# A change to a kernel

A Trainium2 kernel in Tile. Each change is traced through the code before it is run; then its result is given, and at the end why.

## The kernel

This version passes the check below.

~~~python
import math
from contextlib import ExitStack
import concourse.bass as bass
import concourse.tile as tile
from concourse import mybir
from concourse.masks import make_identity
from concourse._compat import with_exitstack
FP = mybir.dt.float32
AF = mybir.ActivationFunctionType
ALU = mybir.AluOpType
AX = mybir.AxisListType
P = 128
LN_EPS = 1e-5
MASKED = -1e9
UNIT = -MASKED
@with_exitstack
def kernel_body(
    ctx: ExitStack,
    tc: tile.TileContext,
    x: bass.AP,
    enc: bass.AP,
    mask: bass.AP,
    wq_w: bass.AP,
    wq_b: bass.AP,
    wk_w: bass.AP,
    wk_b: bass.AP,
    wv_w: bass.AP,
    wv_b: bass.AP,
    wo_w: bass.AP,
    wo_b: bass.AP,
    wf_re: bass.AP,
    wf_im: bass.AP,
    ffn_b: bass.AP,
    dft_cos: bass.AP,
    dft_sin: bass.AP,
    out: bass.AP,
):
    nc = tc.nc
    B, S, D = x.shape
    K = enc.shape[1]
    DH = 32
    H = D // DH
    NC = D // P
    NR = P // DH
    HH = H // 2
    TG = 4
    GQ = TG * P
    assert K == P and S % GQ == 0 and NC == 4 and NR == 4
    SCALE = 1.0 / math.sqrt(DH)
    const = ctx.enter_context(tc.tile_pool(name="const", bufs=1))
    big = ctx.enter_context(tc.tile_pool(name="big", bufs=1))
    work = ctx.enter_context(tc.tile_pool(name="work", bufs=2))
    small = ctx.enter_context(tc.tile_pool(name="small", bufs=4))
    ps_sc = ctx.enter_context(
        tc.tile_pool(name="ps_sc", bufs=2, space=bass.MemoryType.PSUM)
    )
    ps_tp = ctx.enter_context(
        tc.tile_pool(name="ps_tp", bufs=2, space=bass.MemoryType.PSUM)
    )
    ps_mm = ctx.enter_context(
        tc.tile_pool(name="ps_mm", bufs=2, space=bass.MemoryType.PSUM)
    )
    HD = D // 2
    HC = NC // 2
    def big_tile(tag, bufs, name):
        return big.tile([P, NC, D], FP, tag=tag, bufs=bufs, name=name)
    def chunks(rows):
        return rows.rearrange("(c p) n -> p c n", p=P)
    def const_tile(shape, name):
        return const.tile(shape, FP, tag=name, name=name)
    ident = const_tile([P, P], "ident")
    make_identity(nc, ident)
    ctx.enter_context(tc.manual_schedule())
    flip = const_tile([P, P], "flip")
    nc.vector.tensor_copy(flip, ident[:, P - 1 :: -1])
    power = const_tile([P, TG], "power")
    nc.vector.memset(power, -0.5)
    ngroups = B * S // GQ
    last = ngroups - 1
    def place(i):
        return divmod(i * GQ, S)
    rows, groups, masks = {}, {}, {}
    def load_rows(i):
        b, q0 = place(i)
        rows[i] = []
        for t in range(TG):
            xt = work.tile([P, D], FP, tag="rows", bufs=TG, name=f"rows_{i}_{t}")
            nc.sync.dma_start(xt, x[b, q0 + t * P : q0 + (t + 1) * P, :])
            rows[i].append(xt)
    def load_residual(i):
        b, q0 = place(i)
        xs = groups[i] = big_tile("x", 2, f"x_{i}")
        for t in range(TG):
            nc.sync.dma_start(xs[:, t, :], x[b, q0 + t * P : q0 + (t + 1) * P, :])
    def load_mask(i):
        b, q0 = place(i)
        mt = masks[i] = work.tile([P, TG, K], FP, tag="mask", name=f"mask_{i}")
        nc.sync.dma_start(
            mt, mask[b, 0, q0 : q0 + GQ, :].rearrange("(t p) k -> p t k", p=P)
        )
    bk = const_tile([P, NC], "bk")
    nc.scalar.dma_start(bk, wk_b.rearrange("(c p) -> p c", p=P))
    bq = const_tile([P, NC], "bq")
    nc.scalar.dma_start(bq, wq_b.rearrange("(c p) -> p c", p=P))
    wk = big_tile("qT", 2, "wk")
    wv = big_tile("qT", 2, "wv")
    wq = const_tile([P, NC, D], "wq")
    enc_sb = []
    for b in range(B):
        e = work.tile([P, D], FP, tag="norm", bufs=3, name=f"enc_{b}")
        nc.sync.dma_start(e, enc[b])
        enc_sb.append(e)
    nc.scalar.dma_start(wk, chunks(wk_w))
    load_rows(0)
    nc.scalar.dma_start(wq, chunks(wq_w))
    load_mask(0)
    nc.sync.dma_start(wv, chunks(wv_w))
    bv = const_tile([P, D], "bv")
    nc.sync.dma_start(bv, wv_b.partition_broadcast(P))
    wr = big_tile("x", 2, "wr")
    wi = big_tile("x", 2, "wi")
    row0 = work.tile([1, 2, D], FP, tag="w", bufs=5, name="row0")
    load_rows(1)
    nc.sync.dma_start(wr[:, :HC, :], chunks(wf_re[1 : HD + 1, :]))
    nc.sync.dma_start(wr[:, HC:, :], chunks(wf_re[HD:, :]))
    nc.sync.dma_start(row0[:, 0, :], wf_re[0:1, :])
    nc.sync.dma_start(row0[:, 1, :], wf_im[0:1, :])
    nc.sync.dma_start(wi[:, :HC, :], chunks(wf_im[1 : HD + 1, :]))
    nc.sync.dma_start(wi[:, HC:, :], chunks(wf_im[HD:, :]))
    dft = big_tile("pt", 6, "dft")
    nc.sync.dma_start(dft[:, :HC, :], chunks(dft_cos[HD:, :]))
    nc.sync.dma_start(dft[:, HC:, :], chunks(dft_sin[HD:, :]))
    wo = const_tile([P, NC, D], "wo")
    nc.sync.dma_start(wo, chunks(wo_w))
    bo = const_tile([P, D], "bo")
    nc.sync.dma_start(bo, wo_b.partition_broadcast(P))
    bf = const_tile([P, D], "bf")
    nc.sync.dma_start(bf, ffn_b.partition_broadcast(P))
    def transpose_rows(dst, src, name, eng):
        ps = ps_tp.tile([P, NC, P], FP, tag="tp", name=f"tp_{name}")
        for c in range(NC):
            nc.tensor.transpose(ps[:, c, :], src[:, c * P : (c + 1) * P], ident)
        if eng is nc.scalar:
            nc.scalar.copy(dst, ps)
        else:
            eng.tensor_copy(dst, ps)
    def chain(name, lhs, rhs, width=D):
        ps = ps_mm.tile([P, D], FP, tag="mm", name=name)
        for c in range(NC):
            nc.tensor.matmul(
                ps[:, :width], lhs(c), rhs(c), start=(c == 0), stop=(c == NC - 1)
            )
        return ps[:, :width]
    def statistics(xt, mv, name):
        st = small.tile([P, 6], FP, tag="st", name=f"st_{name}")
        nc.vector.bn_stats(st, xt)
        nc.vector.bn_aggr(mv, st)
    def inverse_deviations(rstd, var):
        nc.gpsimd.tensor_scalar(rstd, var, LN_EPS, None, ALU.add)
        nc.gpsimd.tensor_tensor(rstd, rstd, power[:, : rstd.shape[1]], ALU.pow)
    def normalize(dst, src, mv, rstd):
        nc.vector.tensor_scalar(
            dst, src, mv[:, 0:1], rstd, ALU.subtract, ALU.mult
        )
    rels, stats, xnTs, qTs = {}, {}, {}, {}
    def relative(i):
        rels[i] = []
        for t in range(TG):
            d = work.tile([P, D], FP, tag="rel", bufs=4, name=f"rel_{i}_{t}")
            xt = rows[i][t]
            nc.gpsimd.tensor_scalar(d, xt, xt[:, 0:1], None, ALU.subtract)
            rels[i].append(d)
    def query_statistics(i, first, end):
        if first == 0:
            mv = small.tile([P, TG, 2], FP, tag="mv", name=f"mv_{i}")
            rstd = small.tile([P, TG], FP, tag="rstd", name=f"rstd_{i}")
            stats[i] = mv, rstd
        mv, rstd = stats[i]
        for t in range(first, end):
            statistics(rels[i][t], mv[:, t, :], f"a{i}_{t}")
        if end == TG:
            inverse_deviations(rstd, mv[:, :, 1])
    def query_norm(i, t):
        mv, rstd = stats[i]
        normalize(rels[i][t], rels[i][t], mv[:, t, :], rstd[:, t : t + 1])
    def query_transposes(i, t):
        if t == 0:
            xnTs[i] = big_tile("xnT", 1, f"xnT_{i}")
        transpose_rows(
            xnTs[i][:, :, t * P : (t + 1) * P], rels[i][t], f"a{i}_{t}", nc.scalar
        )
    class Queries:
        def __init__(self, i, g):
            self.i, self.g = i, g
        def pe(self):
            i, g = self.i, self.g
            if g == 0:
                qTs[i] = big_tile("qT", 2, f"qT_{i}")
            self.ps = chain(
                f"q_{i}_{g}",
                lambda c: wq[:, c, g * P : (g + 1) * P],
                lambda c: xnTs[i][:, c, :],
            )
        def evict(self):
            nc.scalar.activation(
                qTs[self.i][:, self.g, :],
                self.ps,
                AF.Identity,
                bias=bq[:, self.g : self.g + 1],
            )
        on_vector = False
    weights = {}
    def scores(i, t):
        b = place(i)[0]
        sc = [
            ps_sc.tile([P, 2, NC, K], FP, tag="sc", name=f"sc_{i}_{t}_{hf}")
            for hf in range(2)
        ]
        for g in range(NC):
            for r in range(NR):
                rows = slice(r * DH, (r + 1) * DH)
                nc.tensor.matmul(
                    sc[r // 2][:, r % 2, g, :],
                    qTs[i][rows, g, t * P : (t + 1) * P],
                    kT[rows, g, b * K : (b + 1) * K],
                    start=True,
                    stop=True,
                )
        return sc
    class Softmax:
        def __init__(self, i, t, hf, sc):
            self.n = f"{i}_{t}_{hf}"
            self.sc = sc
            self.mrow = masks[i][:, t, :].unsqueeze(1).to_broadcast([P, HH, K])
        def masked(self):
            self.w = work.tile([P, HH, K], FP, tag="w", bufs=5, name=f"w_{self.n}")
            nc.vector.tensor_tensor(
                self.w, self.sc.rearrange("p r g k -> p (r g) k"), self.mrow, ALU.mult
            )
        def maxima(self):
            w = self.w
            nc.vector.scalar_tensor_tensor(w, w, 0.0, w, ALU.is_equal, ALU.subtract)
            self.nmax = small.tile([P, HH], FP, tag="nmax", name=f"nmax_{self.n}")
            nc.vector.tensor_reduce(self.nmax, w, AX.X, ALU.min)
            nc.vector.tensor_scalar(self.nmax, self.nmax, UNIT, None, ALU.mult)
        def exponentials(self):
            w = self.w
            self.den = small.tile([P, HH], FP, tag="den", name=f"den_{self.n}")
            for h in range(HH):
                nc.scalar.activation(
                    w[:, h, :],
                    w[:, h, :],
                    AF.Exp,
                    bias=self.nmax[:, h : h + 1],
                    scale=-UNIT,
                    accum_out=self.den[:, h : h + 1],
                )
        def divided(self):
            w = self.w
            rden = small.tile([P, HH], FP, tag="rden", name=f"rden_{self.n}")
            nc.vector.reciprocal(rden, self.den)
            nc.gpsimd.tensor_tensor(
                w, w, rden.unsqueeze(2).to_broadcast([P, HH, K]), ALU.mult
            )
    pts = {}
    def transposed_weights(i, t, first, end):
        if t == 0 and first == 0:
            pts[i] = [big_tile("pt", 6, f"pt_{i}_{g}") for g in range(NC)]
        ws = weights[i, t]
        for g in range(first, end):
            ps = ps_tp.tile([P, NR, P], FP, tag="tp", name=f"tpw_{i}_{t}_{g}")
            for r in range(NR):
                nc.tensor.transpose(
                    ps[:, r, :], ws[r // 2].w[:, (r % 2) * NC + g, :], ident
                )
            nc.scalar.copy(pts[i][g][:, :, t * P : (t + 1) * P], ps)
    cTs = {}
    def context(i, first, end):
        b = place(i)[0]
        if first == 0:
            cTs[i] = big_tile("cT", 1, f"cT_{i}")
        cT = cTs[i]
        for g in range(first, end):
            ps = ps_mm.tile([P, GQ], FP, tag="mm", name=f"c_{i}_{g}")
            for r in range(NR):
                h = g * NR + r
                nc.tensor.matmul(
                    ps[r * DH : (r + 1) * DH, :],
                    v[:, b, h * DH : (h + 1) * DH],
                    pts[i][g][:, r, :],
                    start=True,
                    stop=True,
                )
            nc.scalar.copy(cT[:, g, :], ps)
    def output_bias(i):
        xs = groups[i]
        for t in range(TG):
            nc.gpsimd.tensor_tensor(xs[:, t, :], xs[:, t, :], bo, ALU.add)
    fstats = {}
    class Project:
        def __init__(self, i, t):
            self.i, self.t = i, t
        def pe(self):
            i, t = self.i, self.t
            self.ps = chain(
                f"o_{i}_{t}",
                lambda c: cTs[i][:, c, t * P : (t + 1) * P],
                lambda c: wo[:, c, :],
            )
        def evict(self):
            xt = groups[self.i][:, self.t, :]
            nc.vector.tensor_tensor(xt, self.ps, xt, ALU.add)
        on_vector = True
    def ffn_statistics(i, t):
        n = f"f{i}_{t}"
        mv = small.tile([P, 2], FP, tag="mvf", name=f"mv_{n}")
        rstd = small.tile([P, 1], FP, tag="rstdf", name=f"rstd_{n}")
        statistics(groups[i][:, t, :], mv, n)
        inverse_deviations(rstd, mv[:, 1:2])
        fstats[i, t] = mv, rstd
    norms, nTs = {}, {}
    def ffn_norm(i, t):
        xt = groups[i][:, t, :]
        mv, rstd = fstats.pop((i, t))
        n = work.tile([P, D], FP, tag="norm", bufs=3, name=f"norm_f{i}_{t}")
        normalize(n, xt, mv, rstd)
        nc.gpsimd.tensor_tensor(xt, xt, bf, ALU.add)
        norms[i, t] = n
    def ffn_transposes(i, t):
        nTs[i, t] = work.tile([P, NC, P], FP, tag="nT", name=f"nT_{i}_{t}")
        transpose_rows(nTs[i, t], norms.pop((i, t)), f"f{i}_{t}", nc.scalar)
    class Ffn:
        def __init__(self, i, t):
            self.i, self.t = i, t
        def pe(self):
            nT = nTs.pop((self.i, self.t))
            self.ps = chain(
                f"y_{self.i}_{self.t}",
                lambda c: nT[:, c, :],
                lambda c: m_ffn[:, c, :],
            )
        def evict(self):
            b, q0 = place(self.i)
            xt = groups[self.i][:, self.t, :]
            nc.vector.tensor_tensor(xt, self.ps, xt, ALU.add)
            nc.sync.dma_start(
                out[b, q0 + self.t * P : q0 + (self.t + 1) * P, :], xt
            )
        on_vector = True
    encT = work.tile([P, NC, B * K], FP, tag="w", bufs=5, name="encT")
    kT = const_tile([P, NC, B * K], "kT")
    v = const_tile([P, B, D], "v")
    def keys():
        for b in range(B):
            transpose_rows(
                encT[:, :, b * K : (b + 1) * K], enc_sb[b], f"enc_{b}", nc.scalar
            )
        for g in range(NC):
            ps = chain(
                f"k_{g}",
                lambda c: wk[:, c, g * P : (g + 1) * P],
                lambda c: encT[:, c, :],
                B * K,
            )
            nc.vector.tensor_scalar(
                kT[:, g, :], ps, bk[:, g : g + 1], SCALE / UNIT, ALU.add, ALU.mult
            )
    class Values:
        def __init__(self, b):
            self.b = b
        def pe(self):
            self.ps = chain(
                f"v_{self.b}",
                lambda c: encT[:, c, self.b * K : (self.b + 1) * K],
                lambda c: wv[:, c, :],
            )
        def evict(self):
            nc.vector.tensor_tensor(v[:, self.b, :], self.ps, bv, ALU.add)
        on_vector = True
    m_ffn = const_tile([P, NC, D], "m_ffn")
    half = big_tile("pt", 6, "half")
    cols = big.tile([P, 4, HC, HD], FP, tag="cT", bufs=1, name="cols")
    class FoldRows:
        def __init__(self, name, t, other, sign, c):
            self.name, self.t, self.other, self.sign = name, t, other, sign
            self.c = c
        def pe(self):
            t, c = self.t, self.c
            self.low = ps_mm.tile([P, D], FP, tag="mm", name=f"low_{self.name}_{c}")
            nc.tensor.matmul(
                self.low, flip, t[:, HC - 1 - c, :], start=True, stop=True
            )
        def evict(self):
            t, c = self.t, self.c
            total, high = t[:, HC - 1 - c, :], t[:, HC + c, :]
            nc.vector.tensor_tensor(total, self.low, high, ALU.add)
            if c == 0:
                nc.vector.tensor_copy(total[0:1, :], high[0:1, :])
            nc.vector.tensor_tensor(high, high, self.low, ALU.subtract)
            if c == 0:
                nc.vector.tensor_scalar(
                    high[0:1, :], row0[:, self.other, :], self.sign, None, ALU.mult
                )
        on_vector = True
    def fold_columns():
        nc.vector.memset(dft[0:1, HC, :], 1.0)
        up, down = slice(HD + 1, D), slice(HD - 1, 0, -1)
        rp, rm, ip, im = wr[:, :HC, :], wr[:, HC:, :], wi[:, :HC, :], wi[:, HC:, :]
        for k, (x1, x2, op, first) in enumerate(
            (
                (rp[:, :, up], rp[:, :, down], ALU.add, rp[:, :, HD : HD + 1]),
                (im[:, :, up], im[:, :, down], ALU.add, im[:, :, HD : HD + 1]),
                (ip[:, :, down], ip[:, :, up], ALU.subtract, rp[:, :, 0:1]),
                (rm[:, :, up], rm[:, :, down], ALU.subtract, im[:, :, 0:1]),
            )
        ):
            nc.vector.tensor_tensor(cols[:, k, :, 1:], x1, x2, op)
            nc.vector.tensor_copy(cols[:, k, :, 0:1], first)
    class Half:
        def __init__(self, what, g):
            self.what, self.g = what, g
        def pe(self):
            what, g = self.what, self.g
            self.ps = chain(
                f"half_{what}_{g}",
                lambda i: cols[
                    :,
                    2 * what + i // HC,
                    HC - 1 - i if i < HC else i - HC,
                    g * P : (g + 1) * P,
                ],
                lambda i: dft[:, i, :],
            )
        def evict(self):
            nc.scalar.copy(half[:, self.what * HC + self.g, :], self.ps)
        on_vector = False
    class FfnMatrix:
        def __init__(self, g):
            self.g = g
        def pe(self):
            g = self.g
            self.ps = chain(
                f"m_{g}",
                lambda i: half[:, i, g * P : (g + 1) * P],
                lambda i: dft[:, i, :],
            )
        def evict(self):
            nc.scalar.mul(m_ffn[:, self.g, :], self.ps, 1.0 / D)
        on_vector = False
    carried = []
    def run(job):
        job.pe()
        job.evict()
    def call(work):
        for f, *args in work:
            f(*args)
    def slot(i, t, chains, turned=None, early=(), pool=(), on_a=(), on_b=(), on_c=(), end=()):
        first, second, third = chains
        sc = scores(i, t)
        halves = weights[i, t] = [Softmax(i, t, hf, sc[hf]) for hf in range(2)]
        halves[0].masked()
        while carried:
            carried.pop(0).evict()
        call(pool)
        call(early)
        halves[0].maxima()
        def start(job):
            if job:
                job.pe()
                if not job.on_vector:
                    job.evict()
        def finish(job):
            if job and job.on_vector:
                job.evict()
        start(first)
        if turned:
            transposed_weights(*turned, 0, NC // 2)
        halves[0].exponentials()
        halves[1].masked()
        finish(first)
        call(on_a)
        halves[1].maxima()
        start(second)
        if turned:
            transposed_weights(*turned, NC // 2, NC)
        halves[1].exponentials()
        halves[0].divided()
        finish(second)
        call(on_b)
        if third:
            third.pe()
            if end:
                third.evict()
            else:
                carried.append(third)
        call(end)
        halves[1].divided()
        call(on_c)
    relative(0)
    query_statistics(0, 0, TG)
    keys()
    for t in range(TG):
        query_norm(0, t)
        query_transposes(0, t)
    for g in range(NC):
        run(Queries(0, g))
    relative(1)
    query_statistics(1, 0, TG)
    for t in range(TG):
        query_norm(1, t)
    folds = [
        FoldRows(name, w, other, sign, c)
        for name, w, other, sign in (("wr", wr, 1, -1.0), ("wi", wi, 0, 1.0))
        for c in range(HC)
    ]
    halves_of = [Half(what, g) for what in range(2) for g in range(HC)]
    m = [FfnMatrix(g) for g in range(NC)]
    none = [None] * TG
    for i in range(ngroups):
        p, pp, n, nn = i - 1, i - 2, i + 1, i + 2
        has_n, has_nn = n <= last, nn <= last
        q = [Queries(n, g) for g in range(NC)] if has_n else none
        q_nn = Queries(nn, 0) if has_nn else None
        o = [Project(p, t) for t in range(TG)] if p >= 0 else none
        f_pp = [Ffn(pp, t) for t in range(TG)] if pp >= 0 else none
        f_p = Ffn(p, 0) if p >= 0 else None
        if i == 0:
            first, second = [Values(0), Values(1), q[0]], [q[1], q[2], q[3]]
            third, fourth = halves_of[:3], [halves_of[3], m[0], q_nn]
        else:
            if i == 1:
                first, second = [m[1], m[2], q[1]], [q[2], q[3], m[3]]
            else:
                first, second = [f_pp[1], f_pp[2], q[1]], [q[2], q[3], f_pp[3]]
            third, fourth = o[:3], [o[3], f_p, q_nn]
        def ahead(*work):
            return list(work) if has_nn else []
        def behind(*work):
            return list(work) if p >= 0 else []
        def before(*work):
            return list(work) if pp >= 0 else []
        call(ahead((load_rows, nn)))
        if has_n:
            load_mask(n)
        call(before((load_residual, p)))
        slot(
            i,
            0,
            first,
            turned=(p, TG - 1) if p >= 0 else None,
            early=(
                [(query_transposes, n, t) for t in range(TG)]
                if i == 0
                else before((ffn_transposes, pp, 1), (ffn_transposes, pp, 2))
            ),
            pool=ahead((relative, nn)),
            on_b=before((ffn_norm, pp, 3)) + ahead((query_statistics, nn, 0, 2)),
            end=behind((context, p, 0, 2)),
        )
        slot(
            i,
            1,
            second,
            turned=(i, 0),
            early=behind((context, p, 2, NC)) + before((ffn_transposes, pp, 3)),
            pool=behind((output_bias, p)) if p > 0 else [],
            on_b=ahead((query_statistics, nn, 2, TG)),
            on_c=ahead((query_norm, nn, 0), (query_norm, nn, 1)),
            end=[(run, job) for job in folds] + [(fold_columns,)] if i == 0 else [],
        )
        if i == 0:
            load_residual(0)
        slot(
            i,
            2,
            third,
            turned=(i, 1),
            early=ahead((query_transposes, nn, 0), (query_transposes, nn, 1)),
            pool=behind((output_bias, p)) if p == 0 else [],
            on_b=behind((ffn_statistics, p, 0))
            + ahead((query_norm, nn, 2), (query_norm, nn, 3)),
            on_c=behind((ffn_statistics, p, 1), (ffn_norm, p, 0)),
        )
        slot(
            i,
            3,
            fourth,
            turned=(i, 2),
            early=ahead((query_transposes, nn, 2), (query_transposes, nn, 3))
            + behind((ffn_transposes, p, 0)),
            on_a=behind((ffn_statistics, p, 2)),
            on_b=behind((ffn_statistics, p, 3), (ffn_norm, p, 1)),
            on_c=behind((ffn_norm, p, 2)),
        )
    while carried:
        carried.pop(0).evict()
    p = last - 1
    load_residual(last)
    f = [Ffn(p, t) for t in range(TG)]
    ffn_transposes(p, 1)
    ffn_transposes(p, 2)
    run(f[1])
    ffn_norm(p, 3)
    run(f[2])
    ffn_transposes(p, 3)
    output_bias(last)
    run(f[3])
    transposed_weights(last, TG - 1, 0, NC)
    context(last, 0, NC)
    o = [Project(last, t) for t in range(TG)]
    f = [Ffn(last, t) for t in range(TG)]
    for t in range(2):
        run(o[t])
        ffn_statistics(last, t)
        ffn_norm(last, t)
    for t in range(TG):
        ffn_transposes(last, t)
        if t + 2 < TG:
            run(o[t + 2])
            ffn_statistics(last, t + 2)
            ffn_norm(last, t + 2)
        run(f[t])
_INS = [
    "x",
    "ctx_1024",
    "mask_Bx1xSxS2_fk0",
    "L0_xattn_wq_w",
    "L0_xattn_wq_b",
    "L0_xattn_wk_w",
    "L0_xattn_wk_b",
    "L0_xattn_wv_w",
    "L0_xattn_wv_b",
    "L0_xattn_wo_w",
    "L0_xattn_wo_b",
    "L0_ffn_w_freq_real",
    "L0_ffn_w_freq_imag",
    "L0_ffn_bias",
]
def kernel(**inputs):
    import numpy as np
    import concourse.bacc as bacc
    from concourse.bass_utils import run_bass_kernel_spmd
    arrays = {f"in_{n}_dram": np.ascontiguousarray(inputs[n]) for n in _INS}
    d = arrays["in_x_dram"].shape[-1]
    turn = np.arange(d)
    angle = 2.0 * np.pi * (np.outer(turn, turn) % d) / d
    arrays["dft_cos_dram"] = np.cos(angle).astype(np.float32)
    arrays["dft_sin_dram"] = np.sin(angle).astype(np.float32)
    nc = bacc.Bacc("TRN2", target_bir_lowering=False, num_devices=1)
    args = [
        nc.dram_tensor(n, a.shape, mybir.dt.from_np(a.dtype), kind="ExternalInput").ap()
        for n, a in arrays.items()
    ]
    shape = arrays["in_x_dram"].shape
    args.append(nc.dram_tensor("out_0_dram", shape, FP, kind="ExternalOutput").ap())
    with tile.TileContext(nc) as tc:
        kernel_body(tc, *args)
    r = run_bass_kernel_spmd(nc, [arrays], core_ids=[0])
    return r.results[0]["out_0_dram"]
~~~

## The check

Each version is built for the chip and then run in the instruction-level simulator with its race detector on. The run must end, and the outputs must be finite and agree with the reference within bounds. A version can fail by a data race, a semaphore race, a deadlock, NaN or inf, wrong values, a read of memory that it has not written, or a refusal by the build. The simulator fills memory that was never written with NaN and refuses most reads of bytes that still belong to an earlier tile. Tile gives a tile its slot at its first write; tiles of one tag take their slots in the order in which the code first writes them, while other ready work may be reordered; a deadlock over slots is found when the kernel is built. The race detector takes semaphore waits and drains, with what follows from them, as order. Queue order serves between TensorE's matmuls and transposes, except in the row-tile case below; on another engine it does not order a compute instruction's write after an earlier compute instruction's read, whatever the distance. It also counts as data races, when nothing orders them, two engines on one PSUM bank and 32-partition quadrant, reads included; two matmuls from different row tiles of one tiling mode into one bank and quadrant; and two Pool instructions in which different Q7 cores both read or both write the same 16 partitions, the cores being counted from each operand's start partition. A wait on an engine's compute instruction covers its earlier compute instructions. Most reads of SBUF or PSUM bytes last written under another tensor's name are refused, padding included.

## Change 1, to the kernel above

~~~diff
--- before.py
+++ after.py
@@ -114,19 +114,19 @@
     load_rows(0)
     nc.scalar.dma_start(wq, chunks(wq_w))
     load_mask(0)
+    wr = big_tile("x", 2, "wr")
+    wi = big_tile("x", 2, "wi")
+    row0 = work.tile([1, 2, D], FP, tag="w", bufs=5, name="row0")
+    nc.sync.dma_start(row0[:, 0, :], wf_re[0:1, :])
+    nc.sync.dma_start(row0[:, 1, :], wf_im[0:1, :])
+    nc.sync.dma_start(wr[:, :HC, :], chunks(wf_re[1 : HD + 1, :]))
+    nc.sync.dma_start(wr[:, HC:, :], chunks(wf_re[HD:, :]))
+    nc.sync.dma_start(wi[:, :HC, :], chunks(wf_im[1 : HD + 1, :]))
+    nc.sync.dma_start(wi[:, HC:, :], chunks(wf_im[HD:, :]))
+    load_rows(1)
     nc.sync.dma_start(wv, chunks(wv_w))
     bv = const_tile([P, D], "bv")
     nc.sync.dma_start(bv, wv_b.partition_broadcast(P))
-    wr = big_tile("x", 2, "wr")
-    wi = big_tile("x", 2, "wi")
-    row0 = work.tile([1, 2, D], FP, tag="w", bufs=5, name="row0")
-    load_rows(1)
-    nc.sync.dma_start(wr[:, :HC, :], chunks(wf_re[1 : HD + 1, :]))
-    nc.sync.dma_start(wr[:, HC:, :], chunks(wf_re[HD:, :]))
-    nc.sync.dma_start(row0[:, 0, :], wf_re[0:1, :])
-    nc.sync.dma_start(row0[:, 1, :], wf_im[0:1, :])
-    nc.sync.dma_start(wi[:, :HC, :], chunks(wf_im[1 : HD + 1, :]))
-    nc.sync.dma_start(wi[:, HC:, :], chunks(wf_im[HD:, :]))
     dft = big_tile("pt", 6, "dft")
     nc.sync.dma_start(dft[:, :HC, :], chunks(dft_cos[HD:, :]))
     nc.sync.dma_start(dft[:, HC:, :], chunks(dft_sin[HD:, :]))
@@ -163,12 +163,12 @@
             dst, src, mv[:, 0:1], rstd, ALU.subtract, ALU.mult
         )
     rels, stats, xnTs, qTs = {}, {}, {}, {}
-    def relative(i):
+    def relative(i, eng):
         rels[i] = []
         for t in range(TG):
             d = work.tile([P, D], FP, tag="rel", bufs=4, name=f"rel_{i}_{t}")
             xt = rows[i][t]
-            nc.gpsimd.tensor_scalar(d, xt, xt[:, 0:1], None, ALU.subtract)
+            eng.tensor_scalar(d, xt, xt[:, 0:1], None, ALU.subtract)
             rels[i].append(d)
     def query_statistics(i, first, end):
         if first == 0:
@@ -178,7 +178,9 @@
         mv, rstd = stats[i]
         for t in range(first, end):
             statistics(rels[i][t], mv[:, t, :], f"a{i}_{t}")
-        if end == TG:
+        if i == 0:
+            inverse_deviations(rstd[:, first:end], mv[:, first:end, 1])
+        elif end == TG:
             inverse_deviations(rstd, mv[:, :, 1])
     def query_norm(i, t):
         mv, rstd = stats[i]
@@ -351,6 +353,7 @@
     kT = const_tile([P, NC, B * K], "kT")
     v = const_tile([P, B, D], "v")
     def keys():
+        nc.vector.tensor_scalar(bk, bk, SCALE / UNIT, None, ALU.mult)
         for b in range(B):
             transpose_rows(
                 encT[:, :, b * K : (b + 1) * K], enc_sb[b], f"enc_{b}", nc.scalar
@@ -362,8 +365,8 @@
                 lambda c: encT[:, c, :],
                 B * K,
             )
-            nc.vector.tensor_scalar(
-                kT[:, g, :], ps, bk[:, g : g + 1], SCALE / UNIT, ALU.add, ALU.mult
+            nc.scalar.activation(
+                kT[:, g, :], ps, AF.Identity, bias=bk[:, g : g + 1], scale=SCALE / UNIT
             )
     class Values:
         def __init__(self, b):
@@ -403,7 +406,6 @@
                 )
         on_vector = True
     def fold_columns():
-        nc.vector.memset(dft[0:1, HC, :], 1.0)
         up, down = slice(HD + 1, D), slice(HD - 1, 0, -1)
         rp, rm, ip, im = wr[:, :HC, :], wr[:, HC:, :], wi[:, :HC, :], wi[:, HC:, :]
         for k, (x1, x2, op, first) in enumerate(
@@ -496,23 +498,26 @@
         call(end)
         halves[1].divided()
         call(on_c)
-    relative(0)
-    query_statistics(0, 0, TG)
     keys()
+    relative(0, nc.vector)
+    for t in range(TG):
+        query_statistics(0, t, t + 1)
     for t in range(TG):
         query_norm(0, t)
         query_transposes(0, t)
-    for g in range(NC):
-        run(Queries(0, g))
-    relative(1)
-    query_statistics(1, 0, TG)
-    for t in range(TG):
-        query_norm(1, t)
     folds = [
         FoldRows(name, w, other, sign, c)
         for name, w, other, sign in (("wr", wr, 1, -1.0), ("wi", wi, 0, 1.0))
         for c in range(HC)
     ]
+    for g in range(NC):
+        run(Queries(0, g))
+        run(folds[g])
+    fold_columns()
+    relative(1, nc.gpsimd)
+    query_statistics(1, 0, TG)
+    for t in range(TG):
+        query_norm(1, t)
     halves_of = [Half(what, g) for what in range(2) for g in range(HC)]
     m = [FfnMatrix(g) for g in range(NC)]
     none = [None] * TG
@@ -553,7 +558,7 @@
                 if i == 0
                 else before((ffn_transposes, pp, 1), (ffn_transposes, pp, 2))
             ),
-            pool=ahead((relative, nn)),
+            pool=ahead((relative, nn, nc.gpsimd)),
             on_b=before((ffn_norm, pp, 3)) + ahead((query_statistics, nn, 0, 2)),
             end=behind((context, p, 0, 2)),
         )
@@ -566,10 +571,12 @@
             pool=behind((output_bias, p)) if p > 0 else [],
             on_b=ahead((query_statistics, nn, 2, TG)),
             on_c=ahead((query_norm, nn, 0), (query_norm, nn, 1)),
-            end=[(run, job) for job in folds] + [(fold_columns,)] if i == 0 else [],
         )
         if i == 0:
             load_residual(0)
+            nc.vector.memset(dft[0:1, HC, :], 1.0)
+        if i == last:
+            load_residual(last)
         slot(
             i,
             2,
@@ -595,7 +602,6 @@
     while carried:
         carried.pop(0).evict()
     p = last - 1
-    load_residual(last)
     f = [Ffn(p, t) for t in range(TG)]
     ffn_transposes(p, 1)
     ffn_transposes(p, 2)
~~~

### Trace

1. The hunks, in order.
 - Loads: `wr`, `wi` (tag "x", 2 slots) and `row0` (tag "w", 5 slots) move ahead of `load_rows(1)` (tag "rows", 4 slots), `wv` and `bv`, all on the SP queue.
 - `relative` takes an engine.
 - `query_statistics`, group 0: `inverse_deviations` runs per slice of `rstd`, `mv`.
 - `keys`: `bk` is scaled once; `kT` is evicted by ScalarE from tag "mm".
 - `fold_columns` loses the `dft` memset.
 - Start-up: `keys()` comes first, group 0 goes to VectorE, folds alternate with `Queries(0, g)`, then `fold_columns()`.
 - The `pool` call passes `nc.gpsimd`.
 - Slot 1 loses its `end`; the memset moves after slot 1 of i = 0; `load_residual(last)` (tag "x") moves from behind the loop to between slots 1 and 2 of i = last.

2. Load order. Can SP block on `load_rows(1)`? `rows_1_0` needs the slot of `rows_0_0`, which is read by `relative(0, nc.vector)`. VectorE must first do only the `bk` scaling, which needs the `bk` DMA on the ACT queue. `rows_0` is queued on SP before the blocked DMA. The reads of `rows_0` need nothing behind it. `wk` and `enc` also precede it. `wv` waits behind it, but its first reader is `Values(0)` in slot 0. No cycle here.

3. Keys. Before: (ps + bk) · SCALE/UNIT. After: ps · SCALE/UNIT + bk · SCALE/UNIT, with `bk` rescaled exactly once. The Trainium skill's page on ScalarE activation gives func(scale · in + bias), so the values agree up to rounding. A PSUM source and an SBUF destination are legal there, and the bias is [128, 1].

4. Group 0 statistics. Trips t = 0..3 call with (0,1), (1,2), (2,3), (3,4). Only the first has `first == 0`, so `mv` and `rstd` are made once. `mv[:, t:t+1, 1]` is [P, 1], `rstd[:, t:t+1]` is [P, 1], and `power[:, :1]` matches. All four columns are written before `query_norm(0, t)` reads them. The later `relative(1, nc.gpsimd)` takes "rel" slots after `query_transposes(0, t)` has read the old ones, in code order too.

5. Folds. `folds[0]`, `folds[1]` work on `wr` and `folds[2]`, `folds[3]` on `wi`; each needs `flip`, its weight and, for c = 0, `row0`. `run(folds[g])` writes a "mm" tile and evicts it at once, so the two slots rotate: q, low, q, low. `fold_columns()` reads all four halves afterwards and fills `cols` 0..3, column 0 included. `cols` is read by `halves_of[0]` in slot 2 of i = 0; `cT_0` is first written at i = 1. Sound.

6. The memset. Can a chain read `dft[0:1, HC, :]` before the 1.0? The first readers of `dft` are `halves_of[:3]`, the chains of slot 2 at i = 0. The memset is written after slot 1, and the DMA into the same place was written at start-up; Tile orders all three. That closes it.

7. `load_residual(0)` after slot 1 of i = 0 takes one slot of tag "x"; `wr` and `wi` have had their last reads in `fold_columns`. `load_residual(1)` at i = 2 takes the other.

8. The moved `load_residual(last)`. Which tiles of tag "x" are alive there? At i = last, p = last − 1 and pp = last − 2. The top of the iteration does `call(before((load_residual, p)))`, so x_{last−1} holds one slot, and x_{last−2} holds the other. The earlier tile x_{last−3} was given back for x_{last−1}. Is x_{last−2} finished after slot 1?
 Slot 0 runs `f_pp[1]`, `f_pp[2]`. With `has_n` false, `second` is `[None, None, f_pp[3]]`. In slot 1, `third = f_pp[3]`: `third.pe()` runs, and since `end` is empty the branch is `carried.append(third)`. Its `evict` is reached only by `while carried: carried.pop(0).evict()` inside slot 2, after the new load.

9. What that eviction does: `nc.vector.tensor_tensor(xt, self.ps, xt, ALU.add)` on x_{last−2}, then `nc.sync.dma_start(out[...], xt)`. Both access the tile whose slot x_last needs. x_last's first write, `nc.sync.dma_start(xs[:, 0, :], ...)`, must wait until every accessor of x_{last−2} has finished, the out DMA included. That out DMA stands on SP too, behind the four loads of x_last, under `tc.manual_schedule()`.
 With 4 groups for example: at i = 3, slots hold x_1 and x_2; SP holds [load x_3, ..., out of x_1 row block 3]; load x_3 waits for the latter. The cycle has two members, both on SP.

10. Is this like the `rows_1` case of step 2? There the release came from another engine, so SP's wait could be met. Here the release is behind the wait on the same queue. x_{last−1} cannot supply a slot either: `f_p`, `o[3]` and the tail's `run(f[1..3])` still use it.
 In the removed position the load came after slot 3 of the last trip, so x_{last−2}'s eviction in slot 2 lay ahead of it on SP.

11. Dependence on size. With 2 groups pp is negative at i = 1, x_0 alone is alive and the load fits. The shapes are not printed; the loop's `f_pp` stages indicate at least three groups, for which step 9 holds at the last trip. If the builder let the out DMA overtake the load, the wait would clear; the manual schedule speaks against that.

12. Weighing. Keys, statistics, folds and memset close. The one fault met is the slot cycle on tag "x" at i = last, present on every schedule that keeps SP's written order, and found when slots are assigned at build. The forecast is a deadlock.

Verdict before the run: it deadlocks (chance of passing: 10 in 100).

### Result

The version deadlocked.

~~~text
DeadlockException: Deadlock detected!
Tile x_7_4267 (needed by I-4268, InstDMACopy from kernel.py::94) is waiting for a slot of tag 'x' of pool 'big' (bufs=2); all of that tag's slots are held by x_5_3541, x_6_4030.
If the tiles on a line above must be live at the same time, raise bufs= for their tag or give some of them another tag.
  line 662, in kernel: with tile.TileContext(nc) as tc:
~~~

## Trying a fix

Steps 8 and 9 found this fault. Tile x_7_4267 is x_last; holders x_5_3541 and x_6_4030 are x_{last−2} and x_{last−1} of tag 'x' (bufs=2). The load must follow the carried eviction inside slot 2, so it belongs between slots 2 and 3.

~~~diff
--- before.py
+++ after.py
@@ -576,6 +576,4 @@
             load_residual(0)
             nc.vector.memset(dft[0:1, HC, :], 1.0)
-        if i == last:
-            load_residual(last)
         slot(
             i,
@@ -589,4 +587,6 @@
             on_c=behind((ffn_statistics, p, 1), (ffn_norm, p, 0)),
         )
+        if i == last:
+            load_residual(last)
         slot(
             i,
~~~

Slot 2 drains carried, so the last addition on x_5 and its out DMA stand on SP before the load of x_7. The load then waits only for work written earlier, and x_6 keeps its own slot. Live tiles stay at two and no space is added. The remaining risk is a fault hidden by the build failure, in the reordered start-up or the ScalarE eviction of kT; both recount as sound. Chance of passing: 90 in 100.

The patched version passed the check.

The pass confirms that the load fits once it stands behind slot 2, and that the build failure hid no second fault that the check finds; the patched version was not run on a chip. The patch cures the fault. It gives up the load's place ahead of slot 2 and keeps it ahead of slot 3 and the tail. Inside slot 2, behind its `while carried` loop, the load would also follow the eviction. Of the last addition on x_5 and its out DMA, only the DMA stands on SP; the addition is a VectorE instruction.

## Why change 1 failed

The deciding rule comes from the check's text and the message: a tile takes its slot at its first write, and can have it only when the last accessor of the tile that held it is done. With SP kept in written order, neither that accessor nor anything it waits for may stand behind the load. Before the change, `load_residual(last)` stood behind the loop, where slot 2 had long issued the carried eviction's out DMA.

On a chip. The build stops while the instructions are being ordered, so no program exists and nothing reaches a chip.

The trace in hindsight. Steps 8 and 9 decided it, and the run bears them out. Step 9's four-group example has the right shape; the kernel has eight groups, which settles step 11's doubt about size, and the refusal shows that the out DMA did not clear the wait by overtaking the load. Step 2 says that VectorE must first do "only the `bk` scaling"; the copy into `flip` and the memset of `power` also come before `relative(0, nc.vector)`, but neither needs a DMA, so the conclusion holds.

To carry over. When a load into a rotating tag is moved earlier in a manually scheduled kernel, find the last accessor of the tile whose slot it takes, including evictions deferred through a list such as `carried`, and check that neither it nor anything it waits for, on whatever engine, is held behind the load in the load's queue.
